# A change to a kernel

A Trainium2 kernel in raw Bass. Each change is traced through the code before it is run; then its result is given, and at the end why.

## The inputs

From the reference program:

~~~python
kernel_name = 'mk_prb_d2_jaxref_r8_9d6a14'
~~~

The reference program's inputs, by name, type and shape:

~~~text
L0_attn_x: float32 [32, 256, 128]
L0_attn_rby: float32 [3]
L0_attn_Wq: float32 [128, 128]
L0_attn_bq: float32 [128]
L0_attn_Wk: float32 [128, 128]
L0_attn_bk: float32 [128]
L0_attn_Wv: float32 [128, 128]
L0_attn_bv: float32 [128]
L0_attn_Wo: float32 [128, 128]
L0_attn_bo: float32 [128]
L0_attn_ln_gamma: float32 [128]
L0_attn_ln_beta: float32 [128]
L0_ffn_Wg: float32 [128, 8]
L0_ffn_W1: float32 [8, 128, 256]
L0_ffn_W2: float32 [8, 256, 128]
L1_attn_qkv_w: float32 [384, 128]
L1_attn_qkv_b: float32 [384]
L1_attn_proj_w: float32 [128, 128]
L1_attn_proj_b: float32 [128]
L1_attn_projection_matrix: float32 [64, 8]
L1_ffn_router_W: float32 [2, 128, 6]
L1_ffn_router_b: float32 [2, 6]
L1_ffn_gate_bias: float32 [2, 6]
L1_ffn_exp_Wup: float32 [6, 128, 128]
L1_ffn_exp_bup: float32 [6, 128]
L1_ffn_exp_Wg: float32 [6, 128, 128]
L1_ffn_exp_bg: float32 [6, 128]
L1_ffn_exp_Wdown: float32 [6, 128, 128]
L1_ffn_exp_bdown: float32 [6, 128]
L1_ffn_share_Wup: float32 [128, 256]
L1_ffn_share_bup: float32 [256]
L1_ffn_share_Wg: float32 [128, 128]
L1_ffn_share_bg: float32 [128]
L1_ffn_share_Wdown: float32 [128, 128]
L1_ffn_share_bdown: float32 [128]
L1_ffn_norm_w: float32 [2, 128]
~~~

## The kernel

This version passes the check below. Parts that the changes do not touch are left out, as marked.

~~~python
import math
from contextlib import ExitStack
import concourse.bass as bass
from concourse import mybir
F32 = mybir.dt.float32
F32R = mybir.dt.float32r
I32 = mybir.dt.int32
ALU = mybir.AluOpType
ACT = mybir.ActivationFunctionType
AX = mybir.AxisListType
P = 128
SEQ = 256
BATCH = 32
TILES = BATCH * SEQ // P
GROUP = 4
HEADS, HD = 16, 8
E0, F0 = 8, 256
CAP = BATCH * SEQ // E0
M = 64
E1, NS, CYCLES = 6, 2, 2
BASE = 32
# ... lines 22 to 31 left out
COLUMN, PACK = {}, 0
# ... lines 33 to 37 left out
def field(core, name):
    at, width = COLUMN[name]
    return core.pack[:, at:at + width]
class Chain:
    def __init__(self, eng, sem, base=0):
        self.eng, self.sem, self.base, self.n = eng, sem, base, 0
    def step(self, ins):
        self.n += 1
        return ins.then_inc(self.sem, 1)
    def link(self, ins):
        self.step(ins)
        self.eng.wait_ge(self.sem, self.base + self.n + BASE)
# ... lines 50 to 53 left out
def carry_wait(core, eng):
    eng.sem_inc(core.passed, 1)
def norm_block(nc, core, x_dram, pack_dram):
    with ExitStack() as ctx:
        sb = lambda name, shape, dt=F32: ctx.enter_context(nc.sbuf_tensor(name, shape, dt))
        sem = lambda name: based(nc, ctx, name)
        xn = sb("n_xn", [P, 2, GROUP, P])
        xnt = sb("n_xnt", [P, 2, GROUP * P])
# ... lines 62 to 68 left out
        vec, half = sem("n_vec"), sem("n_half")
        mv_ready, rstd_ready, xn_ready = sem("n_mv_ready"), sem("n_rstd_ready"), sem("n_xn_ready")
# ... lines 71 to 75 left out
        ident = field(core, "ident")
        ROUNDS = TILES // GROUP // 2
        @block.sync
        def _(sp):
            sp.dma_start(core.pack[:, :], pack_dram).then_inc(w_in, 16)
# ... lines 81 to 83 left out
            sp.wait_ge(x_in, 64 + BASE)
        @block.gpsimd
        def _(pool):
            pool.memset(core.minus_half[:, :], -0.5).then_inc(half, 1)
            pool.wait_ge(half, 1 + BASE)
            with pool.Fori(0, ROUNDS) as i:
                for u in range(2):
                    n = 2 * i + u
                    own = Chain(pool, pool_own, n)
                    pool.wait_ge(mv_ready, 4 * n + 4 + BASE)
                    pool.wait_ge(xn_ready, 8 * i + BASE)
                    carry_wait(core, pool)
# ... lines 96 to 99 left out
                    carry_wait(core, pool)
                    pool.tensor_copy(core.mean[:, bass.ds(n * GROUP, GROUP)], mv[:, u, :, 0]).then_inc(kept, 1)
                    pool.tensor_copy(core.rstd[:, bass.ds(n * GROUP, GROUP)], rstd[:, u]).then_inc(kept, 1)
                    pool.wait_ge(xnt_ready, n + 1 + BASE)
                    carry_wait(core, pool)
                    pool.tensor_copy(core.xnt[:, bass.ds(n * (GROUP * P), GROUP * P)], xnt[:, u]).then_inc(kept, 1)
        @block.vector
        def _(dve):
            dve.wait_ge(x_in, 64 + BASE)
            with dve.Fori(0, ROUNDS) as i:
                for u in range(2):
                    n = 2 * i + u
                    for t in range(GROUP):
                        dve.bn_stats(stats[:, u, t, :], core.x[:, n * GROUP + t, :]).then_inc(vec, 1)
                    dve.wait_ge(vec, 4 * n + 4 + BASE)
                    dve.wait_ge(kept, 6 * i + BASE)
                    carry_wait(core, dve)
                    for t in range(GROUP):
                        dve.bn_aggr(mv[:, u, t, :], stats[:, u, t, :]).then_inc(mv_ready, 1)
# ... lines 119 to 126 left out
        def _(act):
            with act.Fori(0, ROUNDS) as i:
                for u in range(2):
# ... lines 130 to 133 left out
                    act.activation(xnt[:, u], ps_t[u][:, :], ACT.Copy).then_inc(xnt_ready, 1)
                for u in range(2):
                    n = 2 * i + u
                    act.wait_ge(logits_done, n + 1 + BASE)
                    act.activation(core.probs[:, bass.ds(n * GROUP, GROUP), :],
                                   ps_l[u][:, 0:GROUP * E0].rearrange("p (t e) -> p t e", e=E0),
                                   ACT.Copy).then_inc(logits_kept, 1)
# ... lines 141 to 159 left out
def choice_block(nc, core):
    with ExitStack() as ctx:
        sb = lambda name, shape, dt=F32: ctx.enter_context(nc.sbuf_tensor(name, shape, dt))
        sem = lambda name: based(nc, ctx, name)
# ... lines 164 to 181 left out
        ps = ctx.enter_context(nc.psum_tensor("c_ps", [P, 512], F32))
        ps_n = ctx.enter_context(nc.psum_tensor("c_ps_n", [P, 512], F32))
        vec, shifted, exped = sem("c_vec"), sem("c_shifted"), sem("c_exped")
# ... lines 185 to 192 left out
        probs, ident = core.probs, field(core, "ident")
# ... lines 194 to 198 left out
        def _(dve):
# ... lines 200 to 202 left out
            dve.wait_ge(exped, 1 + BASE)
# ... lines 204 to 213 left out
            with dve.Fori(0, VALUE_BITS) as i:
                own = Chain(dve, bits_own, i * 5)
# ... lines 216 to 231 left out
            with dve.Fori(0, INDEX_BITS) as i:
                own = Chain(dve, ties_own, i * 4)
# ... lines 234 to 248 left out
            c.link(dve.tensor_reduce(row[:, :], a[:, :, :], AX.X, ALU.max))
# ... lines 250 to 252 left out
            c.link(dve.tensor_reduce(row[:, :], a[:, :, :], AX.X, ALU.max))
# ... lines 254 to 256 left out
            c.link(dve.tensor_reduce(row2[:, :], work[:, :, :], AX.X, ALU.max))
# ... lines 258 to 260 left out
        def _(act):
            act.wait_ge(shifted, 1 + BASE)
            act.activation(work[:, :, :], work[:, :, :], ACT.Exp).then_inc(exped, 1)
        @block.tensor
        def _(pe):
            same = field(core, "same_expert")
            pe.wait_ge(probs_ready, 1 + BASE)
            for q in range(4):
                last = pe.transpose(ps[:, q * P:(q + 1) * P],
                                    probs[:, 16 * q:16 * q + 16, :].rearrange("p t e -> p (t e)"), ident)
            last.then_inc(turned, 1)
            with pe.Fori(0, VALUE_BITS) as i:
# ... lines 273 to 276 left out
            with pe.Fori(0, INDEX_BITS) as i:
                pe.wait_ge(counted2, i + 1 + BASE)
                pe.matmul(ps_n[:, 0:1], same, count[:, :], start=True, stop=True).then_inc(summed2, 1)
            pe.wait_ge(chosen, 1 + BASE)
            for q in range(4):
# ... lines 282 to 296 stand in the diff
        sem = lambda name: based(nc, ctx, name)
        pb = lambda name, cols: ctx.enter_context(nc.psum_tensor(name, [P, cols], F32))
        G = HEADS // 4
        pe_t = sb("a_pe_t", [P, SEQ])
        pe_bo = sb("a_pe_bo", [P, 2, P])
        ang = sb("a_ang", [P, SEQ])
        turns = sb("a_turns", [P, SEQ])
        small = sb("a_small", [P, 16])
        bq = sb("a_bq", [P, 4])
        bk = sb("a_bk", [P, 4])
        gamma = sb("a_gamma", [P, P])
        wo = sb("a_wo", [P, P])
        xpt = sb("a_xpt", [P, 2, SEQ])
        full = sb("a_full", [P, 2, SEQ])
        upper = sb("a_upper", [P, 2, SEQ], F32R)
        qs = sb("a_qs", [P, 2, G, SEQ], F32R)
        qm = sb("a_qm", [P, G, SEQ], F32R)
        ks = sb("a_ks", [P, G, SEQ], F32R)
        kz = sb("a_kz", [P, 2, G, 4, SEQ], F32R)
        vs = sb("a_vs", [P, 2, 2, HEADS, 32])
        mx = sb("a_mx", [P, 2, 2, HEADS])
        mx_hi = sb("a_mx_hi", [P, 2, HEADS], F32R)
        mrow = sb("a_mrow", [P, 2, HEADS, 32])
        ex = sb("a_ex", [P, 2, 4, SEQ])
        ot = sb("a_ot", [P, G, SEQ])
        rec = sb("a_rec", [P, 2, HEADS])
        at = sb("a_at", [P, 2, HEADS, HD])
        att = sb("a_att", [P, 2, P])
        xpb = sb("a_xpb", [P, 2, P])
        y = sb("a_y", [P, 2, P])
        st = sb("a_st", [P, 2, 6])
        mv = sb("a_mv", [P, 2, 2])
        ve = sb("a_ve", [P, 2])
        rstd = sb("a_rstd", [P, 2])
        z = sb("a_z", [P, 2, P])
        ps_a = [pb(f"a_ps_a{u}", 512) for u in range(2)]
# ... lines 333 to 342 stand in the diff
        m_turned, qm_ready = sem("a_m_turned"), sem("a_qm_ready")
        scored, exped, av_done = sem("a_scored"), sem("a_exped"), sem("a_av_done")
        ot_ready = sem("a_ot_ready")
        o_turned, rec_ready, at_ready = sem("a_o_turned"), sem("a_rec_ready"), sem("a_at_ready")
        at_turned, att_ready, out_made = sem("a_at_turned"), sem("a_att_ready"), sem("a_out_made")
        xn_own, xpb_ready, y_ready = sem("a_xn_own"), sem("a_xpb_ready"), sem("a_y_ready")
        st_ready, mv_ready = sem("a_st_ready"), sem("a_mv_ready")
        ve_ready, rstd_ready, z_ready, z_own, stored = (sem("a_ve_ready"), sem("a_rstd_ready"), sem("a_z_ready"),
# ... lines 351 to 353 left out
        ident = field(core, "ident")
        rby = field(core, "rby")
        red, blue, yellow = rby[:, 0:1], rby[:, 1:2], rby[:, 2:3]
        factor, eps, tmp = small[:, 0:1], small[:, 1:2], small[:, 2:3]
# ... lines 358 to 361 left out
        def _(pool):
            c = Chain(pool, setup)
            c.link(pool.memset(small[:, 8:9], -0.5))
            c.link(pool.tensor_scalar(small[:, 3:4], red, TENSION * HD, float(HD), ALU.mult, ALU.add))
# ... lines 366 to 371 left out
            c.link(pool.tensor_tensor(factor, small[:, 5:6], small[:, 4:5], ALU.mult))
            c.link(pool.tensor_scalar(bq[:, :], field(core, "bq"), factor, None, ALU.mult))
            c.link(pool.tensor_scalar(bk[:, :], field(core, "bk"), field(core, "ones_k"), None, ALU.add))
# ... lines 375 to 380 left out
            c.link(pool.tensor_scalar(wo[:, :], field(core, "wo"), small[:, 6:7], None, ALU.mult))
            pool.memset(mrow[:, :, :, :], 0.0).then_inc(zeroed, 1)
            pool.memset(vs[:, :, :, :, :], 0.0).then_inc(zeroed, 1)
            pool.wait_ge(zeroed, 2 + BASE)
# ... lines 385 to 457 stand in the diff
            c.link(dve.tensor_scalar(small[:, 9:10], yellow, SIN_QUARTER, 1.0, ALU.mult, ALU.add))
            c.link(dve.reciprocal(small[:, 10:11], small[:, 9:10]))
            c.link(dve.tensor_scalar(small[:, 11:12], field(core, "inv_base"), small[:, 10:11], None, ALU.mult))
            c.link(dve.tensor_scalar(ang[:, :], field(core, "positions"), small[:, 11:12], field(core, "phase"), ALU.mult, ALU.add))
# ... lines 462 to 464 left out
            c.link(dve.scalar_tensor_tensor(ang[:, :], turns[:, :], 6.28125 - 2.0 * math.pi, ang[:, :], ALU.mult, ALU.add))
            c.link(dve.tensor_scalar(ang[:, :], ang[:, :], 3.1415925, -3.1415925, ALU.min, ALU.max))
            c.link(dve.memset(kz[:, :, :, :, :].bitcast(F32), 0.0))
            dve.wait_ge(pe_turned, 1 + BASE)
# ... lines 469 to 616 stand in the diff
            for t in range(2):
                last = pe.transpose(ps_a[0][:, t * P:(t + 1) * P], pe_t[:, t * P:(t + 1) * P], ident)
# ... lines 619 to 725 stand in the diff
        sem = lambda name: based(nc, ctx, name)
        pb = lambda name, cols: ctx.enter_context(nc.psum_tensor(name, [P, cols], F32))
        N = GROUP * P
# ... lines 729 to 741 left out
        def _(pe):
            def hidden(n, e):
                for f in range(2):
                    pe.wait_ge(h_ready, (16 * n + 2 * e + f - 3 if e >= 2 else 16 * n) + BASE)
                    pe.matmul(ps_h[2 * (e % 2) + f][:, :], w1[:, e, f, :], core.xnt[:, bass.ds(n * N, N)],
                              start=True, stop=True).then_inc(h_made, 1)
            def output(n, e):
                pe.wait_ge(h_ready, 16 * n + 2 * e + 2 + BASE)
                pe.wait_ge(acc_step, (32 * n + 4 * e - 4 if e >= 1 else 32 * n) + BASE)
                for t in range(GROUP):
                    for f in range(2):
                        last = pe.matmul(ps_y[e % 2][:, t * P:(t + 1) * P], hid[:, e % 2, f, t * P:(t + 1) * P],
                                         w2[:, e, f, :], start=f == 0, stop=f == 1)
                last.then_inc(y_made, 1)
            with pe.Fori(0, ROUNDS) as i:
# ... lines 757 to 774 left out
        def _(dve):
            with dve.Fori(0, ROUNDS) as i:
                for u in range(2):
                    n = 2 * i + u
                    dve.tensor_copy(gate[:, u], core.gates[:, bass.ds(n * GROUP, GROUP), :]).then_inc(gate_ready, 1)
                    dve.wait_ge(gate_ready, n + 1 + BASE)
                    for e in range(E0):
                        dve.wait_ge(y_made, 8 * n + e + 1 + BASE)
                        for t in range(GROUP):
                            ps, out, g = ps_y[e % 2][:, t * P:(t + 1) * P], acc[:, u, t, :], gate[:, u, t, e:e + 1]
# ... lines 785 to 793 left out
def second_block(nc, core, out_dram):
    with ExitStack() as ctx:
        sb = lambda name, shape, dt=F32: ctx.enter_context(nc.sbuf_tensor(name, shape, dt))
        sem = lambda name: based(nc, ctx, name)
        pb = lambda name, cols: ctx.enter_context(nc.psum_tensor(name, [P, cols], F32))
        N = GROUP * P
        C = HEADS // 2
        STEPS = NS + E1
        SUMS = GROUP * (E1 + 1)
        EPS = 1e-6
# ... lines 804 to 823 left out
        first = sb("s_first", [P, GROUP, E1])
# ... lines 825 to 839 left out
        ot = sb("s_ot", [P, 2, 2, P])
        den = sb("s_den", [P, 2, HEADS])
        rec = sb("s_rec", [P, 2, HEADS])
        at = sb("s_at", [P, 2, P])
        att = sb("s_att", [P, 2, P])
# ... lines 845 to 852 left out
        st_ready, mv_ready, ve_ready, rstd_ready = sem("s_st_ready"), sem("s_mv_ready"), sem("s_ve_ready"), sem("s_rstd_ready")
# ... lines 854 to 860 left out
        v_ready, f_own, exped, k_ready = sem("s_v_ready"), sem("s_f_own"), sem("s_exped"), sem("s_k_ready")
        o_own = sem("s_o_own")
        res_ready, fin_done, written = sem("s_res_ready"), sem("s_fin_done"), sem("s_written")
        JOBS = ("TURN", "GATE", "V", "WT", "KVT", "KV", "OT", "O", "AT", "OUT")
        TURN, GATE, V, WT, KVT, KV, OT, O, AT, OUT = range(len(JOBS))
# ... lines 866 to 869 left out
        ident = field(core, "ident")
# ... lines 871 to 885 left out
            def __init__(self, i, j):
                self.b, self.j = 4 * i + j, j
                self.side, self.cyc = j % 2, j // 2
                self.group = 2 * i + self.side
# ... lines 890 to 908 left out
        def _(pool):
# ... lines 910 to 919 left out
            def silu(r, x):
                pool.wait_ge(h_ready, 8 * r.b + x + 1 + BASE)
                pool.wait_ge(th_ready, 8 * r.b + x + 1 + BASE)
                carry_wait(core, pool)
# ... lines 924 to 926 left out
            def inverse_std(r):
                pool.wait_ge(mv_ready, 4 * r.group + 4 + BASE)
                carry_wait(core, pool)
                pool.tensor_scalar(ve[:, :], mv[:, :, 1], 1e-5, None, ALU.add).then_inc(ve_ready, 1)
                pool.wait_ge(ve_ready, r.group + 1 + BASE)
                pool.tensor_tensor(rstd[:, :], ve[:, :], core.minus_half[:, 0:GROUP], ALU.pow).then_inc(rstd_ready, 1)
            def slot(k, prev, run, nxt):
                r, x = behind(k, 1, prev, run)
                if r and x % 2:
                    silu(r, x)
                if k == 1 and nxt and nxt.cyc == 0:
                    inverse_std(nxt)
                if k == 2 and prev:
                    pool.wait_ge(msq_ready, 4 * prev.b + 4 + BASE)
                    carry_wait(core, pool)
                    pool.tensor_scalar(msq[:, :], msq[:, :], 1.0 / P, EPS, ALU.mult, ALU.add).then_inc(rms_own, 1)
                    pool.wait_ge(rms_own, prev.b + 1 + BASE)
                    pool.tensor_tensor(rms[:, :], msq[:, :], core.minus_half[:, 0:GROUP], ALU.pow).then_inc(rms_ready, 1)
                if k == 4 and prev and prev.cyc == 1:
                    pool.wait_ge(cur_ready, 4 * prev.b + 4 + BASE)
                    pool.wait_ge(read[OUT], prev.b + 1 + BASE)
                    pool.tensor_tensor(res[:, prev.side], res[:, prev.side], cur[:, prev.side, CYCLES],
                                       ALU.add).then_inc(fin_done, 1)
                if k == 7 and run.cyc == 0:
                    pool.wait_ge(written, 16 * run.group - 16 + BASE)
                    carry_wait(core, pool)
                    pool.tensor_tensor(res[:, run.side], core.x[:, bass.ds(run.group * GROUP, GROUP), :],
                                       field(core, "pb").unsqueeze(1).broadcast_to([P, GROUP, P]),
                                       ALU.add).then_inc(res_ready, 1)
# ... lines 956 to 1059 left out
            def values(r):
                dve.wait_ge(made[V], r.b + 1 + BASE)
                for t in range(2):
                    ins = dve.tensor_tensor(v[:, r.side, t, :, 0:2 * HD + 2].rearrange("p c (a r) -> p c a r", a=2)[:, :, :, 0:HD],
                                            ps_m[:, tiles(t)].rearrange("p (c a r) -> p c a r", c=C, a=2),
                                            field(core, "vb").rearrange("p (c a r) -> p c a r", c=C, a=2), ALU.add)
                    ins.then_inc(v_ready if t == 0 else read[V], 1)
# ... lines 1067 to 1084 left out
            def finish(r):
                dve.wait_ge(made[OUT], r.b + 1 + BASE)
                dve.wait_ge(res_ready, r.group + 1 + BASE)
                two = slice(2 * r.cyc, 2 * r.cyc + 2)
                dve.tensor_tensor(res[:, r.side, two, :], ps_n[:, 0:256].rearrange("p (t d) -> p t d", t=2),
                                  res[:, r.side, two, :], ALU.add).then_inc(read[OUT], 1)
# ... lines 1091 to 1097 left out
            def norm(r):
                dve.wait_ge(rstd_ready, r.group + 1 + BASE)
                for t in range(GROUP):
                    dve.tensor_scalar(cur[:, r.side, 0, t, :], core.x[:, r.group * GROUP + t, :], mv[:, t, 0:1],
                                      rstd[:, t:t + 1], ALU.subtract, ALU.mult).then_inc(xn_ready, 1)
# ... lines 1103 to 1151 left out
            def exp(r, i):
                job, kq, t = FEATURES[i]
                act.wait_ge(c_read, CJ * r.b + job + 1 + BASE)
                act.activation(feat[:, i], feat[:, i], ACT.Exp).then_inc(exped, 1)
                if kq == 0:
                    act.wait_ge(exped, 4 * r.b + i + 1 + BASE)
                    act.activation(feat[:, i], feat[:, i], ACT.Copy, bias=8 * EPS).then_inc(k_ready, 1)
# ... lines 1159 to 1260 left out
            def values(r):
                for t in range(2):
                    last = pe.matmul(ps_m[:, tiles(t)], tokens(r, t), field(core, "vw"), start=True, stop=True)
                last.then_inc(made[V], 1)
# ... lines 1265 to 1300 left out
            def project(r):
                for t in range(2):
                    last = pe.matmul(ps_n[:, tiles(t)], att[:, t, :], field(core, "pw"), start=True, stop=True)
                last.then_inc(made[OUT], 1)
# ... lines 1305 to 1379 left out
    core = Core()
    with ExitStack() as ctx:
        sb = lambda name, shape, dt=F32: ctx.enter_context(nc.sbuf_tensor(name, shape, dt))
        core.passed = ctx.enter_context(nc.semaphore("passed"))
        core.x = sb("x", [P, TILES, P])
        core.pack = sb("pack", [P, PACK])
        core.minus_half = sb("minus_half", [P, 16])
        with ExitStack() as ctx0:
            sb = lambda name, shape, dt=F32: ctx0.enter_context(nc.sbuf_tensor(name, shape, dt))
            core.xnt = sb("xnt", [P, TILES * P])
# ... lines 1390 to 1480 left out
~~~

## The check

Each version is built for the chip and then run in the instruction-level simulator with its race detector on. The run must end, and the outputs must be finite and agree with the reference within bounds. A version can fail by a data race, a semaphore race, a deadlock, NaN or inf, wrong values, a read of memory that it has not written, or a refusal by the build. The simulator fills memory that was never written with NaN and refuses most reads of bytes that still belong to an earlier tile.

## Change 1, to the kernel above

~~~diff
--- before.py
+++ after.py
@@ -282,15 +282,26 @@
                 last = pe.transpose(ps[:, q * P:(q + 1) * P], junk[:, q * P:(q + 1) * P], ident)
             last.then_inc(back, 1)
 class Batch:
-    def __init__(self, n, par, first=False):
-        self.n, self.par, self.first = n, par, first
-def over_batches(eng, first, body, last):
-    first(Batch(0, 0, True))
-    with eng.Fori(0, BATCH // 2 - 1) as i:
-        body(Batch(2 * i, 0), Batch(2 * i + 1, 1))
-        body(Batch(2 * i + 1, 1), Batch(2 * i + 2, 0))
-    body(Batch(BATCH - 2, 0), Batch(BATCH - 1, 1))
-    last(Batch(BATCH - 1, 1))
+    def __init__(self, n, par):
+        self.n, self.par = n, par
+def over_periods(eng, slot):
+    def period(b, at=lambda n: Batch(n, n % 2), steady=False):
+        four = [at(b + d) if steady or 0 <= b + d < BATCH else None for d in (-1, 0, 1, 2)]
+        for u in range(8):
+            slot(u, *four)
+    for b in (-2, -1, 0):
+        period(b)
+    with eng.Fori(0, (BATCH - 4) // 2) as i:
+        for par in (1, 0):
+            period(2 - par, lambda n: Batch(2 * i + n, n % 2), steady=True)
+    for b in range(BATCH - 3, BATCH + 1):
+        period(b)
+USES = [["P0", "R0", "R1", "R2"], ["P1", "R3", "R4", "R5"], ["P2", "V0", "V1", "R6", "R7"], ["P3", "R8", "R9", "R10"],
+        ["P4", "R11", "R12", "R13"], ["P5", "R14", "R15"], ["P6"], ["P7"]]
+def uses(u, r, p):
+    here = [[x for x in slot if (p if x[0] == "P" else r)] for slot in USES]
+    start = sum(len(slot) for slot in here[:u])
+    return [(x[0], int(x[1:]), start + k) for k, x in enumerate(here[u])], [x for slot in here for x in slot]
 def attention_block(nc, core):
     with ExitStack() as ctx:
         sb = lambda name, shape, dt=F32: ctx.enter_context(nc.sbuf_tensor(name, shape, dt))
@@ -333,10 +344,10 @@
         ps_s = [pb(f"a_ps_s{u}", 1024) for u in range(2)]
         ps_o = [pb(f"a_ps_o{u}", 512) for u in range(2)]
         setup, pe_ready, pe_turned, pe_bo_ready = sem("a_setup"), sem("a_pe_ready"), sem("a_pe_turned"), sem("a_pe_bo_ready")
+        split, kz_in = sem("a_split"), [sem(f"a_kz_in{u}") for u in range(2)]
         reduced, dve_set, zeroed = sem("a_reduced"), sem("a_dve_set"), sem("a_zeroed")
         xpt_ready, projected, full_ready = sem("a_xpt_ready"), sem("a_projected"), sem("a_full_ready")
-        upper_ready, q_split, k_split = sem("a_upper_ready"), sem("a_q_split"), sem("a_k_split")
-        kz_in = sem("a_kz_in")
+        upper_ready = sem("a_upper_ready")
         v_made, v_ready = sem("a_v_made"), sem("a_v_ready")
         rows_made, max_done = sem("a_rows_made"), sem("a_max_done")
         mx_own, mrow_ready = sem("a_mx_own"), sem("a_mrow_ready")
@@ -385,73 +396,72 @@
             pool.memset(vs[:, :, :, :, HD:HD + 1], 1.0).then_inc(zeroed, 1)
             pool.wait_ge(pe_turned, 1 + BASE)
             pool.wait_ge(dve_set, 1 + BASE)
-            def a_start(b):
-                if not b.first:
-                    pool.wait_ge(projected, 8 * b.n - 8 + BASE)
-                    pool.wait_ge(v_made, 2 * b.n - 2 + BASE)
-                    carry_wait(core, pool)
-                pool.tensor_tensor(xpt[:, b.par], core.xnt[:, bass.ds(b.n * SEQ, SEQ)], pe_t[:, :],
+            def start(q):
+                pool.wait_ge(projected, 8 * q.n - 8 + BASE)
+                pool.wait_ge(v_made, 2 * q.n - 2 + BASE)
+                carry_wait(core, pool)
+                pool.tensor_tensor(xpt[:, q.par], core.xnt[:, bass.ds(q.n * SEQ, SEQ)], pe_t[:, :],
                                    ALU.add).then_inc(xpt_ready, 1)
-            def a_upper(b, s):
-                pool.wait_ge(full_ready, 8 * b.n + s + 1 + BASE)
-                if s < 2:
-                    pool.wait_ge(k_split, 4 * b.n + BASE)
-                elif s < 6:
-                    pool.wait_ge(q_split, 4 * b.n + s - 1 + BASE)
-                else:
-                    pool.wait_ge(k_split, 4 * b.n + s - 5 + BASE)
+            def upper_half(p, s):
+                pool.wait_ge(full_ready, 8 * p.n + s + 1 + BASE)
+                pool.wait_ge(split, 8 * p.n + s - 1 + BASE)
                 carry_wait(core, pool)
                 pool.tensor_copy(upper[:, s % 2], full[:, s % 2]).then_inc(upper_ready, 1)
-            def b_residual(b):
-                pool.wait_ge(y_ready, 2 * b.n + BASE)
+            def residual(t):
+                pool.wait_ge(y_ready, t.n + BASE)
                 carry_wait(core, pool)
-                own = Chain(pool, xn_own, 2 * b.n)
-                two = bass.ds(2 * b.n, 2)
+                own = Chain(pool, xn_own, 2 * t.n)
+                two = bass.ds(2 * t.n, 2)
                 own.link(pool.tensor_tensor(xpb[:, :, :], core.x[:, two, :],
                                             core.mean[:, two].unsqueeze(2).broadcast_to([P, 2, P]), ALU.subtract))
                 own.link(pool.tensor_tensor(xpb[:, :, :], xpb[:, :, :],
                                             core.rstd[:, two].unsqueeze(2).broadcast_to([P, 2, P]), ALU.mult))
                 pool.tensor_tensor(xpb[:, :, :], xpb[:, :, :], pe_bo[:, :, :], ALU.add).then_inc(xpb_ready, 1)
-            def b_rstd(b):
-                pool.wait_ge(mv_ready, 2 * b.n + 2 + BASE)
+            def inverse_std(t):
+                pool.wait_ge(mv_ready, 2 * t.n + 2 + BASE)
                 carry_wait(core, pool)
                 pool.tensor_scalar(ve[:, :], mv[:, :, 1], eps, None, ALU.add).then_inc(ve_ready, 1)
-                pool.wait_ge(ve_ready, b.n + 1 + BASE)
+                pool.wait_ge(ve_ready, t.n + 1 + BASE)
                 pool.tensor_tensor(rstd[:, :], ve[:, :], core.minus_half[:, 0:2], ALU.pow).then_inc(rstd_ready, 1)
-            def b_finish(b):
-                own = Chain(pool, z_own, 2 * b.n)
-                pool.wait_ge(z_ready, 2 * b.n + 2 + BASE)
+            def finish(t):
+                own = Chain(pool, z_own, 2 * t.n)
+                pool.wait_ge(z_ready, 2 * t.n + 2 + BASE)
                 own.link(pool.tensor_tensor(z[:, :, :], z[:, :, :], gamma[:, :].unsqueeze(1).broadcast_to([P, 2, P]), ALU.mult))
                 own.link(pool.tensor_tensor(z[:, :, :], z[:, :, :],
                                             field(core, "beta").unsqueeze(1).broadcast_to([P, 2, P]), ALU.add))
                 carry_wait(core, pool)
-                pool.tensor_tensor(core.x[:, bass.ds(2 * b.n, 2), :], core.x[:, bass.ds(2 * b.n, 2), :], z[:, :, :],
+                pool.tensor_tensor(core.x[:, bass.ds(2 * t.n, 2), :], core.x[:, bass.ds(2 * t.n, 2), :], z[:, :, :],
                                    ALU.add).then_inc(stored, 1)
-            def stage_a(b):
-                a_start(b)
-                for s in range(8):
-                    a_upper(b, s)
-            def stage_b(b):
-                b_residual(b)
-                b_rstd(b)
-                b_finish(b)
-            def body(b, nxt):
-                stage_a(nxt)
-                stage_b(b)
-            over_batches(pool, stage_a, body, stage_b)
+            def slot(u, t, b, r, p):
+                if p:
+                    upper_half(p, u)
+                if t and u == 1:
+                    residual(t)
+                if t and u == 4:
+                    inverse_std(t)
+                if t and u == 5:
+                    finish(t)
+                if p and u == 6 and not (isinstance(p.n, int) and p.n == BATCH - 1):
+                    start(Batch(p.n + 1, 1 - p.par))
+            start(Batch(0, 0))
+            over_periods(pool, slot)
         @block.sync
         def _(sp):
             sp.wait_ge(dve_set, 1 + BASE)
-            def stage_a(b):
-                sp.wait_ge(k_split, 4 * b.n + 4 + BASE)
-                if not b.first:
-                    sp.wait_ge(scored, 8 * b.n - 8 + BASE)
-                for j in range(4):
-                    sp.dma_start(kz[32 * j:32 * j + 32, b.par, :, j, :].bitcast(F32),
-                                 ks[32 * j:32 * j + 32, :, :].bitcast(F32)).then_inc(kz_in, 16)
-                sp.wait_ge(kz_in, 64 * b.n + 64 + BASE)
-                carry_wait(core, sp)
-            over_batches(sp, stage_a, lambda b, nxt: stage_a(nxt), lambda b: None)
+            with sp.Fori(0, BATCH // 2) as i:
+                for par in range(2):
+                    n = 2 * i + par
+                    for pair in range(2):
+                        two = slice(2 * pair, 2 * pair + 2)
+                        sp.wait_ge(split, 8 * n + 2 * pair + 2 + BASE)
+                        carry_wait(core, sp)
+                        sp.wait_ge(scored, 8 * n - 12 + 4 * pair + BASE)
+                        carry_wait(core, sp)
+                        for j in range(4):
+                            sp.dma_start(kz[32 * j:32 * j + 32, par, two, j, :].bitcast(F32),
+                                         ks[32 * j:32 * j + 32, two, :].bitcast(F32)).then_inc(kz_in[pair], 16)
+            for pair in range(2):
+                sp.wait_ge(kz_in[pair], 64 * BATCH + BASE)
         @block.vector
         def _(dve):
             c = Chain(dve, reduced)
@@ -469,148 +479,122 @@
             dve.tensor_tensor(pe_bo[:, :, :], ps_a[0][:, 0:SEQ].rearrange("p (t d) -> p t d", t=2),
                               field(core, "bo").unsqueeze(1).broadcast_to([P, 2, P]), ALU.add).then_inc(dve_set, 1)
             dve.wait_ge(zeroed, 3 + BASE)
-            def a_split(b, s):
-                g, isq = s % 4, s < 4
-                dve.wait_ge(upper_ready, 8 * b.n + s + 1 + BASE)
-                if s == 4:
-                    dve.wait_ge(kz_in, 64 * b.n + BASE)
-                out = qs[:, b.par, g] if isq else ks[:, g]
-                dve.scalar_tensor_tensor(out, upper[:, s % 2].bitcast(F32), field(core, "lo_q" if isq else "lo_k"),
-                                         full[:, s % 2], ALU.mult, ALU.add).then_inc(q_split if isq else k_split, 1)
-            def a_v(b, t):
-                dve.wait_ge(v_made, 2 * b.n + t + 1 + BASE)
-                if not b.first:
-                    dve.wait_ge(av_done, 8 * b.n - 8 + BASE)
-                dve.tensor_tensor(vs[:, b.par, t, :, 0:HD], ps_a[t][:, 0:P].rearrange("p (h d) -> p h d", d=HD),
+            def halve(p, s):
+                g, isk = s % 4, s < 4
+                dve.wait_ge(upper_ready, 8 * p.n + s + 1 + BASE)
+                if s in (0, 2):
+                    dve.wait_ge(kz_in[s // 2], 64 * p.n + BASE)
+                out = ks[:, g] if isk else qs[:, p.par, g]
+                dve.scalar_tensor_tensor(out, upper[:, s % 2].bitcast(F32), field(core, "lo_k" if isk else "lo_q"),
+                                         full[:, s % 2], ALU.mult, ALU.add).then_inc(split, 1)
+            def values(r, t, place):
+                dve.wait_ge(v_made, 2 * r.n + t + 1 + BASE)
+                dve.wait_ge(av_done, 8 * r.n - 8 + BASE)
+                dve.tensor_tensor(vs[:, r.par, t, :, 0:HD], ps_a[place % 2][:, 0:P].rearrange("p (h d) -> p h d", d=HD),
                                   field(core, "bv").rearrange("p (h d) -> p h d", d=HD), ALU.add).then_inc(v_ready, 1)
-            def a_max(b, s):
+            def maxima(r, s, place):
                 g, t, jp = s // 4, s // 2 % 2, s % 2
-                dve.wait_ge(rows_made, 16 * b.n + s + 1 + BASE)
-                dve.tensor_reduce(mx[:, b.par, t, 4 * g + 2 * jp:4 * g + 2 * jp + 2],
-                                  ps_a[s % 2][:, :].rearrange("p (h k) -> p h k", h=2), AX.X, ALU.max).then_inc(max_done, 1)
-            def b_rows(b):
-                dve.wait_ge(max_done, 16 * b.n + 16 + BASE)
-                dve.tensor_scalar(mx_hi[:, :, :], mx[:, b.par], -1.0, None, ALU.mult).then_inc(mx_own, 1)
-                dve.wait_ge(mx_own, b.n + 1 + BASE)
-                dve.wait_ge(m_turned, 2 * b.n + BASE)
+                dve.wait_ge(rows_made, 16 * r.n + s + 1 + BASE)
+                dve.tensor_reduce(mx[:, r.par, t, 4 * g + 2 * jp:4 * g + 2 * jp + 2],
+                                  ps_a[place % 2][:, :].rearrange("p (h k) -> p h k", h=2), AX.X, ALU.max).then_inc(max_done, 1)
+            def max_rows(r):
+                dve.wait_ge(max_done, 16 * r.n + 16 + BASE)
+                dve.tensor_scalar(mx_hi[:, :, :], mx[:, r.par], -1.0, None, ALU.mult).then_inc(mx_own, 1)
+                dve.wait_ge(mx_own, r.n + 1 + BASE)
+                dve.wait_ge(m_turned, 2 * r.n + BASE)
                 dve.tensor_copy(mrow[:, :, :, 24], mx_hi[:, :, :].bitcast(F32)).then_inc(mrow_ready, 1)
-                dve.scalar_tensor_tensor(mrow[:, :, :, 25], mx[:, b.par], -1.0, mx_hi[:, :, :].bitcast(F32),
+                dve.scalar_tensor_tensor(mrow[:, :, :, 25], mx[:, r.par], -1.0, mx_hi[:, :, :].bitcast(F32),
                                          ALU.mult, ALU.subtract).then_inc(mrow_ready, 1)
-            def b_fold(b, half):
+            def fold(b, half):
                 dve.wait_ge(m_turned, 2 * b.n + half + 1 + BASE)
-                dve.wait_ge(scored, 8 * b.n + BASE)
-                dve.tensor_tensor(qm[:, 2 * half:2 * half + 2, :], ps_o[half][:, :].rearrange("p (g q) -> p g q", g=2),
+                dve.wait_ge(scored, 8 * b.n - 4 + 4 * half + BASE)
+                dve.tensor_tensor(qm[:, 2 * half:2 * half + 2, :], ps_o[0][:, :].rearrange("p (g q) -> p g q", g=2),
                                   qs[:, b.par, 2 * half:2 * half + 2, :].bitcast(F32), ALU.add).then_inc(qm_ready, 1)
-            def b_norm(b, t):
-                ps = ps_o[t][:, :].rearrange("p (h r) -> p h r", r=32)
+            def norm(b, t):
+                ps = ps_o[1][:, :].rearrange("p (h r) -> p h r", r=32)
                 dve.wait_ge(o_turned, 2 * b.n + t + 1 + BASE)
                 dve.reciprocal(rec[:, t, :], ps[:, :, HD]).then_inc(rec_ready, 1)
                 dve.wait_ge(rec_ready, 2 * b.n + t + 1 + BASE)
-                dve.wait_ge(at_turned, 2 * b.n + BASE)
+                dve.wait_ge(at_turned, b.n + BASE)
                 dve.tensor_tensor(at[:, t], ps[:, :, 0:HD], rec[:, t, :].unsqueeze(2).broadcast_to([P, HEADS, HD]),
                                   ALU.mult).then_inc(at_ready, 1)
-            def b_y(b):
+            def sum_y(b):
                 dve.wait_ge(xpb_ready, b.n + 1 + BASE)
+                dve.wait_ge(out_made, b.n + 1 + BASE)
+                dve.tensor_tensor(y[:, :, :], ps_o[1][:, 256:512].rearrange("p (t d) -> p t d", t=2), xpb[:, :, :],
+                                  ALU.add).then_inc(y_ready, 1)
+                dve.wait_ge(y_ready, b.n + 1 + BASE)
                 for t in range(2):
-                    dve.wait_ge(out_made, 2 * b.n + t + 1 + BASE)
-                    dve.tensor_tensor(y[:, t], ps_o[t][:, 128:256], xpb[:, t], ALU.add).then_inc(y_ready, 1)
+                    dve.bn_stats(st[:, t, :], y[:, t]).then_inc(st_ready, 1)
+                dve.wait_ge(st_ready, 2 * b.n + 2 + BASE)
+                carry_wait(core, dve)
                 for t in range(2):
-                    dve.wait_ge(y_ready, 2 * b.n + t + 1 + BASE)
-                    dve.bn_stats(st[:, t, :], y[:, t]).then_inc(st_ready, 1)
-                for t in range(2):
-                    dve.wait_ge(st_ready, 2 * b.n + t + 1 + BASE)
-                    carry_wait(core, dve)
                     dve.bn_aggr(mv[:, t, :], st[:, t, :]).then_inc(mv_ready, 1)
-            def b_z(b):
+            def make_z(b):
                 dve.wait_ge(rstd_ready, b.n + 1 + BASE)
                 dve.wait_ge(stored, b.n + BASE)
                 for t in range(2):
                     dve.tensor_scalar(z[:, t], y[:, t], mv[:, t, 0:1], rstd[:, t:t + 1],
                                       ALU.subtract, ALU.mult).then_inc(z_ready, 1)
-            def stage_a(b):
-                for s in range(8):
-                    a_split(b, s)
-                for t in range(2):
-                    a_v(b, t)
-                for s in range(16):
-                    a_max(b, s)
-            def stage_b_end(b):
-                for t in range(2):
-                    b_norm(b, t)
-                b_y(b)
-                b_z(b)
-            def body(b, nxt):
-                b_rows(b)
-                for s in range(2):
-                    a_split(nxt, s)
-                for half in range(2):
-                    b_fold(b, half)
-                for s in range(2, 8):
-                    a_split(nxt, s)
-                for t in range(2):
-                    a_v(nxt, t)
-                for s in range(12):
-                    a_max(nxt, s)
-                for t in range(2):
-                    b_norm(b, t)
-                for s in range(12, 14):
-                    a_max(nxt, s)
-                b_y(b)
-                for s in range(14, 16):
-                    a_max(nxt, s)
-                b_z(b)
-            def last(b):
-                b_rows(b)
-                for half in range(2):
-                    b_fold(b, half)
-                stage_b_end(b)
-            over_batches(dve, stage_a, body, last)
+            def slot(u, t, b, r, p):
+                if u == 0 and b:
+                    fold(b, 1)
+                if u == 0 and r:
+                    halve(r, 7)
+                for kind, s, place in uses(u, r, p)[0]:
+                    if kind == "V":
+                        values(r, s, place)
+                    if kind == "R":
+                        maxima(r, s, place)
+                if u >= 1 and p:
+                    halve(p, u - 1)
+                if t and u < 2:
+                    norm(t, u)
+                if t and u == 3:
+                    sum_y(t)
+                if t and u == 5:
+                    make_z(t)
+                if r and u == 5:
+                    max_rows(r)
+                if r and u == 7:
+                    fold(r, 0)
+            over_periods(dve, slot)
         @block.scalar
         def _(act):
             act.wait_ge(reduced, 9 + BASE)
             act.activation(pe_t[:, :], ang[:, :], ACT.Sin).then_inc(pe_ready, 1)
             act.wait_ge(setup, 18 + BASE)
-            def a_full(b, s):
-                g, isq = s % 4, s < 4
-                act.wait_ge(projected, 8 * b.n + s + 1 + BASE)
-                if s < 2:
-                    act.wait_ge(k_split, 4 * b.n + BASE)
-                elif s < 6:
-                    act.wait_ge(q_split, 4 * b.n + s - 1 + BASE)
-                else:
-                    act.wait_ge(k_split, 4 * b.n + s - 5 + BASE)
-                act.activation(full[:, s % 2], ps_a[s % 2][:, 0:SEQ], ACT.Identity,
-                               bias=(bq if isq else bk)[:, g:g + 1], scale=factor if isq else 1.0).then_inc(full_ready, 1)
-            def b_exp(b, u):
+            def biased(p, s, place):
+                g, isk = s % 4, s < 4
+                act.wait_ge(projected, 8 * p.n + s + 1 + BASE)
+                act.wait_ge(split, 8 * p.n + s - 1 + BASE)
+                act.activation(full[:, s % 2], ps_a[place % 2][:, 0:SEQ], ACT.Identity,
+                               bias=(bk if isk else bq)[:, g:g + 1], scale=1.0 if isk else factor).then_inc(full_ready, 1)
+            def exp(b, u):
                 act.wait_ge(scored, 8 * b.n + u + 1 + BASE)
-                act.wait_ge(av_done, (8 * b.n + u - 1 if u >= 2 else 8 * b.n) + BASE)
+                act.wait_ge(av_done, 8 * b.n + u - 1 + BASE)
                 act.activation(ex[:, u % 2], ps_s[u % 2][:, :].rearrange("p (j q) -> p j q", j=4), ACT.Exp).then_inc(exped, 1)
-            def b_ot(b, g):
-                act.wait_ge(av_done, 8 * b.n + 2 * g + 2 + BASE)
+            def move_o(b, half):
+                act.wait_ge(av_done, 8 * b.n + 4 * half + 4 + BASE)
                 act.wait_ge(o_turned, 2 * b.n + BASE)
-                act.activation(ot[:, g], ps_o[g % 2][:, 0:SEQ], ACT.Copy).then_inc(ot_ready, 1)
-            def b_att(b, t):
-                act.wait_ge(at_turned, 2 * b.n + t + 1 + BASE)
-                act.activation(att[:, t], ps_o[t][:, 0:P], ACT.Copy).then_inc(att_ready, 1)
-            def stage_a(b):
-                for s in range(8):
-                    a_full(b, s)
-            def units(b, nxt):
-                for u in range(8):
-                    b_exp(b, u)
-                    if nxt and u < 3:
-                        a_full(nxt, 2 * u + 2)
-                        a_full(nxt, 2 * u + 3)
-                    if u % 2 == 0 and u >= 2:
-                        b_ot(b, u // 2 - 1)
-                b_ot(b, 3)
-                for t in range(2):
-                    b_att(b, t)
-            def body(b, nxt):
-                a_full(nxt, 0)
-                a_full(nxt, 1)
-                units(b, nxt)
-            over_batches(act, stage_a, body, lambda b: units(b, None))
+                act.activation(ot[:, 2 * half:2 * half + 2], ps_o[half][:, :].rearrange("p (g q) -> p g q", g=2),
+                               ACT.Copy).then_inc(ot_ready, 1)
+            def move_at(t):
+                act.wait_ge(at_turned, t.n + 1 + BASE)
+                act.activation(att[:, :, :].rearrange("p t d -> p (t d)"), ps_o[1][:, 0:256], ACT.Copy).then_inc(att_ready, 1)
+            def slot(u, t, b, r, p):
+                if u == 0 and t:
+                    move_o(t, 1)
+                for kind, s, place in uses(u, r, p)[0]:
+                    if kind == "P":
+                        biased(p, s, place)
+                if b:
+                    exp(b, u)
+                if u == 2 and t:
+                    move_at(t)
+                if u == 4 and b:
+                    move_o(b, 0)
+            over_periods(act, slot)
         @block.tensor
         def _(pe):
             pe.wait_ge(pe_ready, 1 + BASE)
@@ -619,107 +603,110 @@
             last.then_inc(pe_turned, 1)
             pe.wait_ge(setup, 18 + BASE)
             pe.wait_ge(dve_set, 1 + BASE)
-            def a_project(b, s):
-                g, w = s % 4, field(core, "wq" if s < 4 else "wk")
-                pe.wait_ge(xpt_ready, b.n + 1 + BASE)
-                pe.wait_ge(full_ready, 8 * b.n + s - 1 + BASE) if s >= 2 else pe.wait_ge(max_done, 16 * b.n + BASE)
-                pe.matmul(ps_a[s % 2][:, 0:SEQ], w[:, g * P:(g + 1) * P], xpt[:, b.par],
-                          start=True, stop=True).then_inc(projected, 1)
-            def a_v(b, t):
-                pe.wait_ge(full_ready, 8 * b.n + 7 + t + BASE)
-                pe.matmul(ps_a[t][:, 0:P], xpt[:, b.par, t * P:(t + 1) * P], field(core, "wv"),
+            def bank(r, p, place, order):
+                if place >= 2:
+                    kind, s = order[place - 2][0], int(order[place - 2][1:])
+                    if kind == "P":
+                        pe.wait_ge(full_ready, 8 * p.n + s + 1 + BASE)
+                    if kind == "V":
+                        pe.wait_ge(v_ready, 2 * r.n + s + 1 + BASE)
+                    if kind == "R":
+                        pe.wait_ge(max_done, 16 * r.n + s + 1 + BASE)
+                elif r:
+                    pe.wait_ge(full_ready, 8 * r.n + 7 + place + BASE)
+                return ps_a[place % 2]
+            def project(p, s, ps):
+                g, w = s % 4, field(core, "wk" if s < 4 else "wq")
+                pe.wait_ge(xpt_ready, p.n + 1 + BASE)
+                pe.matmul(ps[:, 0:SEQ], w[:, g * P:(g + 1) * P], xpt[:, p.par], start=True, stop=True).then_inc(projected, 1)
+            def values(r, t, ps):
+                pe.matmul(ps[:, 0:P], xpt[:, r.par, t * P:(t + 1) * P], field(core, "wv"),
                           start=True, stop=True).then_inc(v_made, 1)
-            def a_rows(b, s):
+            def rows(r, s, ps):
                 g, t, jp = s // 4, s // 2 % 2, s % 2
-                if s == 0:
-                    pe.wait_ge(q_split, 4 * b.n + 4 + BASE)
-                    pe.wait_ge(kz_in, 64 * b.n + 64 + BASE)
-                pe.wait_ge(max_done, 16 * b.n + s - 1 + BASE) if s >= 2 else pe.wait_ge(v_ready, 2 * b.n + s + 1 + BASE)
-                pe.matmul(ps_a[s % 2][:, :], qs[:, b.par, g, t * P:(t + 1) * P],
-                          kz[:, b.par, g, 2 * jp:2 * jp + 2, :], start=True, stop=True).then_inc(rows_made, 1)
-            def b_turn_max(b):
-                pe.wait_ge(mrow_ready, 2 * b.n + 2 + BASE)
-                pe.wait_ge(y_ready, 2 * b.n + BASE)
-                for half in range(2):
-                    for g in range(2):
-                        for t in range(2):
-                            h = 4 * (2 * half + g)
-                            last = pe.transpose(ps_o[half][:, (2 * g + t) * P:(2 * g + t + 1) * P],
-                                                mrow[:, t, h:h + 4, :].rearrange("p h r -> p (h r)"), ident)
-                    last.then_inc(m_turned, 1)
-            def b_scores(b, u):
+                if s % 4 == 0:
+                    pe.wait_ge(split, 8 * r.n + 5 + g + BASE)
+                    pe.wait_ge(kz_in[g // 2], 64 * r.n + 64 + BASE)
+                pe.matmul(ps[:, :], qs[:, r.par, g, t * P:(t + 1) * P],
+                          kz[:, r.par, g, 2 * jp:2 * jp + 2, :], start=True, stop=True).then_inc(rows_made, 1)
+            def turn_max(r, half):
+                pe.wait_ge(mrow_ready, 2 * r.n + 2 + BASE)
+                if half == 0:
+                    pe.wait_ge(ot_ready, 2 * r.n - 1 + BASE)
+                else:
+                    pe.wait_ge(qm_ready, 2 * r.n + 1 + BASE)
+                for g in range(2):
+                    for t in range(2):
+                        h = 4 * (2 * half + g)
+                        last = pe.transpose(ps_o[0][:, (2 * g + t) * P:(2 * g + t + 1) * P],
+                                            mrow[:, t, h:h + 4, :].rearrange("p h r -> p (h r)"), ident)
+                last.then_inc(m_turned, 1)
+            def scores(b, u):
                 g, kt = u // 2, u % 2
                 pe.wait_ge(qm_ready, 2 * b.n + g // 2 + 1 + BASE)
-                pe.wait_ge(exped, (8 * b.n + u - 1 if u >= 2 else 8 * b.n) + BASE)
+                pe.wait_ge(exped, 8 * b.n + u - 1 + BASE)
                 for j in range(4):
                     last = pe.matmul(ps_s[u % 2][:, j * SEQ:(j + 1) * SEQ], kz[:, b.par, g, j, kt * P:(kt + 1) * P],
                                      qm[:, g, :], start=True, stop=True)
                 last.then_inc(scored, 1)
-            def b_av(b, u):
+            def weighted(b, u):
                 g, kt = u // 2, u % 2
                 pe.wait_ge(exped, 8 * b.n + u + 1 + BASE)
-                if kt == 0:
+                if u == 0:
+                    pe.wait_ge(v_ready, 2 * b.n + 2 + BASE)
                     pe.wait_ge(qm_ready, 2 * b.n + 2 + BASE)
-                    if g >= 2:
-                        pe.wait_ge(ot_ready, 4 * b.n + g - 1 + BASE)
+                if u == 4:
+                    pe.wait_ge(y_ready, b.n + BASE)
+                at_g = slice(SEQ * (g % 2), SEQ * (g % 2) + SEQ)
                 for j in range(4):
-                    last = pe.matmul(ps_o[g % 2][32 * j:32 * j + 32, 0:SEQ], vs[:, b.par, kt, 4 * g + j, :],
+                    last = pe.matmul(ps_o[g // 2][32 * j:32 * j + 32, at_g], vs[:, b.par, kt, 4 * g + j, :],
                                      ex[:, u % 2, j, :], start=kt == 0, stop=kt == 1)
                 last.then_inc(av_done, 1)
-            def b_turn_o(b, t):
-                pe.wait_ge(ot_ready, 4 * b.n + 4 + BASE)
+            def turn_o(b, t):
+                pe.wait_ge(ot_ready, 2 * b.n + 2 + BASE)
+                if t == 1:
+                    pe.wait_ge(at_ready, 2 * b.n + 1 + BASE)
                 for g in range(G):
-                    last = pe.transpose(ps_o[t][:, g * P:(g + 1) * P], ot[:, g, t * P:(t + 1) * P], ident)
+                    last = pe.transpose(ps_o[1][:, g * P:(g + 1) * P], ot[:, g, t * P:(t + 1) * P], ident)
                 last.then_inc(o_turned, 1)
-            def b_turn_at(b, t):
-                pe.wait_ge(at_ready, 2 * b.n + t + 1 + BASE)
-                pe.transpose(ps_o[t][:, 0:P], at[:, t].rearrange("p h d -> p (h d)"), ident).then_inc(at_turned, 1)
-            def b_out(b, t):
-                pe.wait_ge(att_ready, 2 * b.n + t + 1 + BASE)
-                pe.matmul(ps_o[t][:, 128:256], att[:, t], wo[:, :], start=True, stop=True).then_inc(out_made, 1)
-            def stage_a(b):
-                for s in range(8):
-                    a_project(b, s)
+            def turn_at(b):
+                pe.wait_ge(at_ready, 2 * b.n + 2 + BASE)
                 for t in range(2):
-                    a_v(b, t)
-                for s in range(16):
-                    a_rows(b, s)
-            def stage_b(b, nxt):
-                b_turn_max(b)
-                for u in range(8):
-                    b_scores(b, u)
-                    if nxt and u < 3:
-                        a_project(nxt, 2 * u + 2)
-                        a_project(nxt, 2 * u + 3)
-                    if nxt and u == 3:
-                        a_v(nxt, 0)
-                        a_v(nxt, 1)
-                    if nxt and u >= 5:
-                        for s in range(3 * u - 15, 3 * u - 12):
-                            a_rows(nxt, s)
-                    if u >= 1:
-                        b_av(b, u - 1)
-                b_av(b, 7)
-                if nxt:
-                    for s in range(9, 12):
-                        a_rows(nxt, s)
+                    last = pe.transpose(ps_o[1][:, t * P:(t + 1) * P], at[:, t].rearrange("p h d -> p (h d)"), ident)
+                last.then_inc(at_turned, 1)
+            def output(b):
+                pe.wait_ge(att_ready, b.n + 1 + BASE)
                 for t in range(2):
-                    b_turn_o(b, t)
-                if nxt:
-                    a_rows(nxt, 12)
-                    a_rows(nxt, 13)
-                for t in range(2):
-                    b_turn_at(b, t)
-                for t in range(2):
-                    b_out(b, t)
-                if nxt:
-                    a_rows(nxt, 14)
-                    a_rows(nxt, 15)
-            def body(b, nxt):
-                a_project(nxt, 0)
-                a_project(nxt, 1)
-                stage_b(b, nxt)
-            over_batches(pe, stage_a, body, lambda b: stage_b(b, None))
+                    last = pe.matmul(ps_o[1][:, 256 + t * P:256 + (t + 1) * P], att[:, t], wo[:, :], start=True, stop=True)
+                last.then_inc(out_made, 1)
+            def slot(u, t, b, r, p):
+                here, order = uses(u, r, p)
+                if u == 0 and t:
+                    weighted(t, 7)
+                if u == 0 and b:
+                    turn_max(b, 1)
+                for kind, s, place in here:
+                    if kind == "P":
+                        project(p, s, bank(r, p, place, order))
+                if b:
+                    scores(b, u)
+                for kind, s, place in here:
+                    if kind == "V":
+                        values(r, s, bank(r, p, place, order))
+                    if kind == "R":
+                        rows(r, s, bank(r, p, place, order))
+                if u >= 1 and b:
+                    weighted(b, u - 1)
+                if t:
+                    if u < 2:
+                        turn_o(t, u)
+                    if u == 2:
+                        turn_at(t)
+                    if u == 3:
+                        output(t)
+                if r and u == 6:
+                    turn_max(r, 0)
+            over_periods(pe, slot)
 def expert_block(nc, core):
     with ExitStack() as ctx:
         sb = lambda name, shape, dt=F32: ctx.enter_context(nc.sbuf_tensor(name, shape, dt))
~~~

### Trace

1. The hunks, in order.
- `Batch`/`over_batches` become `over_periods`, `USES` and `uses`: roles t, b, r, p = b-1, b, b+1, b+2, in eight slots per period.
- Semaphores: `q_split`, `k_split` and the single `kz_in` go; `split` and two `kz_in` come. The number is equal.
- Pool: `start`, `upper_half`, `residual`, `inverse_std`, `finish` move into slots. Buffers xpt, upper, xpb, rstd, z, core.x.
- SP: the kz copy is cut into two pairs of head groups, under its own Fori.
- Vector: keys are split first, then queries. Both folds read ps_o[0]; both norms and y read ps_o[1].
- Scalar: `move_o` moves two groups at once and `move_at` moves both tiles.
- PE: ps_a alternates by `place`; ps_o[0] holds turned maxima and groups 0-1; ps_o[1] holds groups 2-3 and the later turns.

2. Does every batch pass through every role once? The prologue is b = -2, -1, 0. The Fori has (32-4)/2 = 14 trips of b = 2i+1 and 2i+2: first 1, 2; middle (i=6) 13, 14; last 27, 28. The epilogue is 29..32. Parity: `at(b+d)` gets n = 0..3 or 1..4, and `n % 2` equals the parity of 2i+n. At b=29, p=31; at b=30, p=None; at b=32 only t=31 is left. Coverage is complete on all engines.

3. Do the engines agree on ps_a banks? A full period has 4+4+5+4+4+3+1+1 = 26 places; P6 is 24 (bank 0) and P7 is 25 (bank 1). Period -2 has P0..P7 at places 0..7, ending again with P6 on bank 0 and P7 on bank 1. The next period's places 0 and 1 wait `full_ready, 8 * r.n + 7 + place`, exactly those two reads. Place k >= 2 waits for the reader of place k-2: R1 (2) for P0's activation, R2 (3) for max R0, V1 (10) for P2, R7 (12) for V1. In period 30 only R and V exist, 18 places, and R0 at place 0 waits 8*31+7. Vector, scalar and PE call the same `uses(u, r, p)`. The Trainium skill's PSUM page makes any two-engine overlap in one bank and quadrant an error; these waits exclude it on ps_a.

4. full and upper: `biased` waits split 8n+s-1, so split s-2 is done. For s=0 that is 8n-1, the previous batch's s=6, on full[0]. `upper_half` waits full_ready 8n+s+1 and the same split. `halve` waits upper_ready 8n+s+1, so both reads of full precede the increment of split.

5. Can ks be overwritten under its DMA? `halve` at s=0 waits kz_in[0] >= 64n and at s=2 kz_in[1] >= 64n. Each pair gets four DMAs of 16 per batch, so all transfers of n-1 have fully landed. The DMA page warns that DMAs sharing a semaphore can fill each other's count. Here batch n+1's transfers of a pair need split 8(n+1)+2 or +4, which follow that wait, so the four in flight are exactly the four counted. PE's 64n+64 cannot be met by others.

6. kz[par] was last used by n-2. SP waits scored 8n-12+4*pair = 8(n-2)+4 or +8: scores 0..3 cover groups 0-1, scores 4..7 groups 2-3. The rows of n-2 were issued a period earlier, and the TensorE page says matmuls complete in program order. For n=0 the wait values are 20 and 24 with the base of 32, met at once. The off-diagonal zeros come from the memset before `dve_set`. `rows` waits split 8n+5+g and its pair at R0, R4, R8, R12, so query group g (s=4+g) is ready.

7. qs[p.par] is qs[b.par]: are batch b's readers finished before halve(p,4) in slot 5? `max_rows(b)` waited for all 16 maxima, hence for rows(b), and PE waits for fold(b,1) by `qm_ready` in weighted(b,0), ahead of rows(r,6), whose `rows_made` vector waits for in slot 2. The vector page warns that queue order alone does not protect a read after a write: fold(r,0) reads qs from halve(r,4..5). The rows wait on split and the maxima wait on rows_made, so completion is carried around through PE.

8. ps_o[0]: turn_max(r,0) waits ot_ready 2r-1 = 2b+1, after move_o(b,0). Fold(r,0) reads; turn_max(r,1) waits qm_ready 2r+1; fold(r,1) reads; weighted(r,0) waits qm_ready 2r+2. qm's halves wait scored 8r-4 and 8r, the last readers of groups 0-1 and 2-3 of batch r-1. mrow is rewritten only after m_turned 2r.

9. ps_o[1]: weighted(b,4) waits y_ready b, meaning y of b-1. move_o(t,1) waits av_done 8t+8; turn_o(t,0) waits ot_ready 2t+2; turn_o(t,1) waits at_ready 2t+1; turn_at waits 2t+2; output waits att_ready t+1, after move_at; sum_y waits out_made t+1. One user at a time.

10. Does start=True damage an open sum now that two groups share a bank? The PSUM page says it clears the whole bank on its quadrants. Group 0 is u=0,1; group 1 opens at u=2, when group 0 is closed. For group 3, u=6 is in slot 7 and u=7 is first in the next slot 0; nothing writes ps_o[1] in between. Group 0's u=0 and u=1 have only turn_o(t,1), on ps_o[1], between them. The sums stay whole.

11. Remaining buffers. xpt: start(q) waits projected 8q-8 and v_made 2q-2, all of q-2; `start` last makes 31, since p=31 is an int and is skipped. vs: av_done 8r-8 is all of r-2. ex: av_done 8b+u-1 is u-2, also across batches. ot: o_turned 2b precedes both moves. att: at_turned t+1 follows output(t-1) on PE. at: at_turned n. xpb: y_ready n. z: stored n. mv is rewritten after make_z of the previous batch, whose z_ready pool's finish waits for ahead of the xpb_ready that sum_y waits for.

12. Is there a cycle? Middle period, slot 0: weighted(t,7) needs exp(t,7), earlier; turn_max(b,1) needs fold(b,0), earlier. R1 needs biased(p,0), behind move_o(t,1), which needs weighted(t,7), already issued. R2 needs max R0, behind fold(b,1) and halve(r,7), both supplied. Slot 2: scalar stops at move_at until turn_at; PE needs only biased(p,2), ahead of it, and norm(t,1) from slot 1. Slot 3: halve(p,2) needs kz pair 1 of r, gated by scored 8b, already past. Slot 5: pool's finish needs make_z, behind halve(p,4), whose upper half is from slot 4. Slot 6: turn_max(r,0) needs max_rows of slot 5 and move_o(b,0) of slot 4. Start(p+1) in slot 6 feeds project in the next slot 0. Every wait points backwards.

13. Operands: move_o is [P,2,256] on both sides, move_at [P,256], y [P,2,128] with one PSUM input, all fp32. Bias and scale follow the swap (`bk`, 1.0 and `bq`, factor), as do wk/wq and lo_k/lo_q. The base helper and register use of expressions are left out, so nothing is concluded from them.

14. No fault was found. The riskiest new access is the kz pair write under scores of n-2, closed by `sp.wait_ge(scored, 8 * n - 12 + 4 * pair + BASE)`; next is the shared ps_o[0], closed by the qm_ready wait in `turn_max`. The forecast is that the version passes, with small remaining doubt over a missed ordering or a register limit in the larger loop.

Verdict before the run: it passes the check (chance of passing: 88 in 100).

### Result

The version passed the check.

## Why change 1 passed

A near version deadlocked:

~~~text
DeadlockException: Deadlock detected!
simulate(): machine quiescent with 8 timeline(s) still parked — deadlock:
  Core 0: DVE waits for PE, PE waits for DVE.
  The program has branches, so an instruction said to be still to come may never run.
  Core 0: DVE is stuck at I-1432 (Reciprocal, kernel.py:515): a_o_turned (Sem156) is 32 and must be >= 33. PE I-2805 (Matmult, kernel.py:669) would add 1, but comes 5 instructions after I-2796, where PE is stuck; 11 more instructions would add to it.
[cut]
~~~

From that version to this one:

~~~diff
--- before.py
+++ after.py
@@ -455,4 +455,5 @@
                         two = slice(2 * pair, 2 * pair + 2)
                         sp.wait_ge(split, 8 * n + 2 * pair + 2 + BASE)
+                        carry_wait(core, sp)
                         sp.wait_ge(scored, 8 * n - 12 + 4 * pair + BASE)
                         carry_wait(core, sp)
@@ -541,8 +542,4 @@
                 if u == 0 and r:
                     halve(r, 7)
-                if u >= 1 and p:
-                    halve(p, u - 1)
-                if t and u < 2:
-                    norm(t, u)
                 for kind, s, place in uses(u, r, p)[0]:
                     if kind == "V":
@@ -550,4 +547,8 @@
                     if kind == "R":
                         maxima(r, s, place)
+                if u >= 1 and p:
+                    halve(p, u - 1)
+                if t and u < 2:
+                    norm(t, u)
                 if t and u == 3:
                     sum_y(t)
~~~

The fragile place is the vector order in slot 0. On PE, R0, R1, R2 (places 1, 2, 3) come before `turn_o(t, 0)`, and R2 reuses R0's bank, so `bank` makes it wait `max_done, 16 * r.n + s + 1` for `maxima(r, 0)`. `norm(t, 0)` waits `o_turned, 2 * b.n + t + 1`, which only that later `turn_o` supplies. This version runs the `uses(u, r, p)[0]` loop before `norm(t, u)`, so PE gets its maxima first and each wait points backwards.

The near version put `norm(t, u)` ahead of that loop. Vector then waits for `turn_o(t, 0)`, while PE, in order, waits for a maximum that vector has not issued. The message fits: `a_o_turned` is 32 and must be at least 33, which less BASE 32 is 2*0+1, so t=0 and b=1, the first loop trip. DVE is stuck at the Reciprocal in `norm`; the PE increment comes 5 instructions after PE's stuck one. The message does not name PE's wait; it is likely R2's `max_done`.

The rule is from the code: both queues run in order, so no wait may depend on an instruction behind the other engine's blocked one if that one in turn waits for an instruction behind the wait. The simulator pass settles nothing about the chip.

The trace in hindsight. The forecast was right. Step 12 decided it: "R2 needs max R0, behind fold(b,1) and halve(r,7)" is the edge that the near version breaks, though it never says that `norm(t, 0)` must stay behind the maxima. Step 14 ranks the kz write as riskiest and leaves this order out.

Step 10 is false where it says group 0 has "only turn_o(t,1), on ps_o[1], between them": P2, four score matmuls, V0, V1, R6 and R7 also lie between u=0 and u=1. They write ps_a and ps_s, so its conclusion holds. Step 12 is too narrow where it says that in slot 2 "PE needs only biased(p,2)" and `norm(t,1)`: before `turn_at`, R6 and R7 also wait `v_ready` for V0 and V1, which vector reads in that same slot. Vector's waits there do not depend on `move_at`, so no cycle follows.

The run settles step 14's doubts, a missed ordering and a register limit, for build and simulator only. Step 13 leaves the unprinted base helper open rather than guessing.

To carry over. When work of several batches is interleaved in slots on in-order engines, check within each slot that a consumer waiting for a late PE instruction stands behind every vector step that earlier PE instructions need to free their PSUM banks.
